# A change to a kernel

A Trainium2 kernel in raw Bass. Each change is traced through the code before it is run; then its result is given, and at the end why.

## The inputs

From the reference program:

~~~python
kernel_name = 'mk_decoder_preln_d1_seqx_r4_e38f59'
~~~

The reference program's inputs, by name, type and shape:

~~~text
x: float32 [2, 1024, 256]
ctx_1024: float32 [2, 154, 256]
mask_BxS2_ik0: int32 [2, 154]
L0_attn_norm_w: float32 [256]
L0_attn_in_w: float32 [1288, 256]
L0_attn_conv_w: float32 [768, 4]
L0_attn_conv_b: float32 [768]
L0_attn_dt_bias: float32 [8]
L0_attn_A_log: float32 [8]
L0_attn_D_param: float32 [8]
L0_attn_gnorm_w: float32 [512]
L0_attn_out_w: float32 [256, 512]
L0_attn_scorer_w1: float32 [64, 256]
L0_attn_scorer_w2: float32 [1, 64]
L0_attn_summ_w: float32 [64, 256]
L0_attn_q_w: float32 [64, 256]
L0_attn_k_w: float32 [64, 64]
L0_attn_v_w: float32 [256, 64]
L0_attn_gate_w: float32 [256, 512]
L0_xattn_q_w: float32 [256, 256]
L0_xattn_q_b: float32 [256]
L0_xattn_k_w: float32 [256, 256]
L0_xattn_k_b: float32 [256]
L0_xattn_v_w: float32 [256, 256]
L0_xattn_v_b: float32 [256]
L0_ffn_Wr: float32 [8, 256]
L0_ffn_br: float32 [8]
L0_ffn_W1: float32 [8, 1024, 256]
L0_ffn_b1: float32 [8, 1024]
L0_ffn_W2: float32 [8, 256, 1024]
L0_ffn_b2: float32 [8, 256]
~~~

## The kernel

This version passes the check below. Parts that the changes do not touch are left out, as marked.

~~~python
from contextlib import ExitStack
import numpy as np
import concourse.bass as bass
from concourse import mybir
F32 = mybir.dt.float32
I32 = mybir.dt.int32
BF16 = mybir.dt.bfloat16
ALU = mybir.AluOpType
ACT = mybir.ActivationFunctionType
AX = mybir.AxisListType.X
ds = bass.ds
P = 128
EPS = 1e-5
NEG = -1e30
B, T, D = 2, 1024, 256
NT = B * T // P
TB = T // P
KD = D // P
DI, NS, H, HP = 512, 128, 8, 64
# ... lines 20 to 23 left out
POOL, SD = 50, 64
LK, XH, HD = 154, 16, 16
KT = 32
KM = LK - KT
GH, NG = 4, 4
# ... lines 29 to 57 left out
def build(nc, a, out):
    x_flat = a["x"].rearrange("b t d -> (b t) d")
    out_flat = out.rearrange("b t d -> (b t) d")
    with ExitStack() as ctx:
        def sb(name, shape, dt=F32):
            return ctx.enter_context(nc.sbuf_tensor(name, shape, dt))
# ... lines 64 to 75 left out
        banks = ctx.enter_context(nc.psum_tensor("banks", [P, 8, 512], F32))
        bank = [banks[:, i, :] for i in range(8)]
# ... lines 78 to 81 left out
        featT = sb("featT", [P, KD, B * T])
# ... lines 83 to 122 left out
        ident = sb("ident", [P, P])
# ... lines 124 to 137 left out
        nrm = sb("nrm", [P, 6, NT])
        dts = sb("dts", [P, 8, NT * H])
        ssq = sb("ssq", [P, 4, NT])
        eps_col = sb("eps_col", [P, 1])
# ... lines 142 to 157 left out
        GREATER_AT = [sum(TB - m for m in range(k)) * P for k in range(TB + 1)]
        greater = cut([GREATER_AT[TB] // 2]).bitcast(BF16)
        onehot = cut([NT, POOL])
        pool_tokT = cut([B, KD, POOL])
        pool_rows = wk_pad[:, 0, :].rearrange("p (b d) -> p b d", b=B)
        GW = D + POOL
        side_w = cut([KD, B, GW])
        vals = cut([B, 2 * D])
# ... lines 166 to 174 left out
        wq_dense = cut([KD, D])
        vbias = cut([B, POOL])
# ... lines 177 to 210 left out
        pos_i = sb("pos_i", [P, POOL], I32)
        pos = sb("pos", [P, POOL])
# ... lines 213 to 216 left out
        pos_void = sb("pos_void", [P, POOL])
        mean_s = sb("mean_s", [P, B, 2])
        red = sb("red", [P, 3, 2])
        VOID = 4096.0
        hrow = ybuf[:, 2 * FF:2 * FF + 2 * D].rearrange("p (a d) -> p a d", a=2)
        VAL_BANK = (2, 7)
# ... lines 223 to 228 stand in the diff
        max_cols = neg_max.rearrange("p (g h c) -> p g h c", g=NG, h=GH)
        prob_t = prob_t.rearrange("p (g n) -> p g n", g=NG)
        st4 = ybuf[:, (XH + NG) * P:(XH + NG) * P + 4 * D].rearrange("p (a d) -> p a d", a=4)
        head_o = ybuf[:, (XH + NG) * P + 2 * D:(XH + NG) * P + 4 * D].rearrange("p (a d) -> p a d", a=2)
        bias_cols = sb("bias_cols", [P, 2, NG])
# ... lines 234 to 241 left out
        def parts(v, *shapes):
            at_, out_ = 0, []
            for shape in shapes:
                n = int(np.prod(shape))
                w = v[:, at_:at_ + n]
# ... lines 247 to 251 left out
                at_ += n
# ... lines 253 to 265 left out
        attnT, gate_t, upd, logit = parts(prob_b[:, :], [2, 2 * P], [2, D], [2, 2 * D], [2, 2 * POOL])
# ... lines 267 to 282 left out
        S = sem
        N_SMALL = 8
        @block.sync
        def _(sp):
# ... lines 287 to 311 left out
            def load_cum(t, p, wait):
# ... lines 313 to 315 left out
                sp.dma_start(cum_all[:, p, :, :].rearrange("p h n -> p (h n)"),
                             cum_dram[ds(row, 1), :].broadcast_to([P, H * P])).then_inc(S(f"cum_loaded{p}"), 16)
# ... lines 318 to 355 left out
            for n, name in enumerate(("q_b", "k_b")):
                sp.dma_start(bias_rows[:, n, :, 0:HD], a[name].rearrange("(g h d) -> g h d", g=NG, h=GH)).then_inc(S("x_w_loaded"), 16)
# ... lines 358 to 367 left out
            for t in range(NT):
                if t == NT - 1:
                    sp.wait_ge(S("q_mm"), NT)
# ... lines 371 to 378 left out
        def _(pool):
            pool.memset(ones[:, :], 1.0).then_inc(pool_once, reached("ones_set"))
            pool.memset(ident[:, :], 0.0).then_inc(pool_once, reached("mask_init"))
# ... lines 382 to 390 left out
            pool.iota(pos_i[:, :], pattern=[[1, POOL]], base=0, channel_multiplier=0).then_inc(pool_once, reached("pos_set"))
# ... lines 392 to 404 left out
            def decay_state(t):
# ... lines 406 to 408 left out
                pool.tensor_tensor(sv, sv, heads(dec[:, ds(t * H, H)], HP), ALU.mult).then_inc(S("state_decayed"), 1)
            def sum_squares(t, p):
                pool.wait_ge(S("sq_ready"), t + 1)
                pool.tensor_tensor(sq[:, p, 0:2, :], sq[:, p, 0:2, :], sq[:, p, 2:4, :], ALU.add).then_inc(S("sq_part"), 1)
                pool.wait_ge(S("sq_part"), t + 1)
                pool.tensor_tensor(sq[:, p, 0, :], sq[:, p, 0, :], sq[:, p, 1, :], ALU.add).then_inc(S("sq_summed"), 1)
# ... lines 415 to 439 left out
            pool.memset(bias_rows[:, 1, :, HD + 1:HD + 2], -4.0).then_inc(pool_once, reached("bias_rows_cleared_1"))
            pool.wait_ge(S("x_w_loaded"), 16 * 9)
            pool.memset(wk_pad, 0.0).then_inc(S("pads_zero"), 1)
            pool.wait_ge(S("pads_zero"), 1)
            pool.tensor_copy(wk_pad.rearrange("p k (h c) -> p (k h) c", c=32)[:, :, 0:HD],
                             wk_dense.rearrange("p k (h d) -> p (k h) d", d=HD)).then_inc(S("pads_ready"), 1)
            for b in range(B):
                pool.tensor_copy(tail_ctx[:, b, :, :].rearrange("p k (r c) -> p k r c", c=KT),
                                 ctxT[:, b, :, KM:LK].unsqueeze(2).broadcast_to([P, KD, GH, KT])).then_inc(S("pads_ready"), 1)
            pool.memset(v_tail, 0.0).then_inc(S("pads_zero"), 1)
            pool.memset(v_main, 0.0).then_inc(S("pads_zero"), 1)
            pool.wait_ge(S("pads_zero"), 3)
            pool.memset(v_main[:, :, :, HD:HD + 1], 1.0).then_inc(S("pads_zero"), 1)
            pool.memset(key_tail, 0.0).then_inc(S("pads_zero"), 1)
            pool.wait_ge(S("pads_zero"), 5)
            for h in range(GH):
# ... lines 456 to 458 left out
                pool.memset(v_tail[r, :, :, 32 * h + HD:32 * h + HD + 1], 1.0).then_inc(S("v_ones_set"), 1)
            pool.wait_ge(S("v_ones_set"), GH)
# ... lines 461 to 472 left out
            pool.wait_ge(S("keys_masked"), 16 * B * GH)
            for h in range(GH):
                r = slice(32 * h, 32 * h + 32)
                if h:
                    pool.wait_ge(S("key_tail_ready"), h)
                pool.tensor_copy(key_tail[r, :, :, 32 * h:32 * h + KT], keys[r, :, :, KM:LK]).then_inc(S("key_tail_ready"), 1)
            pool.wait_ge(S("key_tail_ready"), GH)
            AHEAD = 4
            def add_y(n):
                xv = xres[:, 2 * n:2 * n + 2, :].rearrange("p a d -> p (a d)")
                pool.tensor_tensor(xv, xv, y_tok[:, 2 * n:2 * n + 2, :].rearrange("p a d -> p (a d)"), ALU.add).then_inc(S("res_y_added"), 1)
# ... lines 484 to 489 left out
            for n in range(NT // 2):
                pool.wait_ge(S("upd_ready"), n + 1)
                pool.wait_ge(S("res_y_added"), n + 1)
                xv = xres[:, 2 * n:2 * n + 2, :].rearrange("p a d -> p (a d)")
                pool.tensor_tensor(xv, xv, upd[:, n % 2, :], ALU.add).then_inc(S("x1_ready"), 1)
                if n + AHEAD < NT // 2:
                    add_y(n + AHEAD)
                if n == 4:
                    pool.wait_ge(S("select_mm"), B)
                    pool.wait_ge(S("res_y_added"), NT // 2)
                    pool.memset(ybuf[:, NG * P:3 * NG * P], 0.0).then_inc(S("pads_zero"), 1)
# ... lines 501 to 533 left out
        def _(act):
# ... lines 535 to 544 left out
            def row_sd(part, tiles):
                r = slice(tiles[0], tiles[-1] + 1)
                act.wait_ge(dve_once, at(f"ln_var_{part}"))
                act.activation(nrm[:, 0, r], mv[:, r, 1], ACT.Sqrt, bias=eps_col[:, :]).then_inc(act_once, reached(f"ln_sd_{part}"))
                act.wait_ge(dve_once, at(f"rms_var_{part}"))
                act.activation(nrm[:, 2, r], nrm[:, 1, r], ACT.Sqrt, bias=eps_col[:, :]).then_inc(act_once, reached(f"rms_sd_{part}"))
            def keep_turned(n):
                act.wait_ge(S("xn_turned"), n + 1)
                for k in range(KD):
                    i = act.activation(featT[:, k, 2 * n * P:(2 * n + 2) * P], in_bank("t", n)[:, k * D:(k + 1) * D], ACT.Identity,
                                       scale=norm_w[:, k:k + 1])
                i.then_inc(S("xnT_ready"), 1)
            def keep_x(n):
# ... lines 558 to 562 left out
                act.activation(raws[j][:, f, TAPS - 1:], in_bank("x", n)[:, :], ACT.Copy).then_inc(S("raw_ready"), 1)
# ... lines 564 to 566 left out
                act.activation(conv[:, f, :], raws[j][:, f, 0:BLK], ACT.Identity, bias=conv_b[:, f:f + 1],
                               scale=conv_w[:, f, 0:1]).then_inc(S("tap0_ready"), 1)
                if j == 0:
                    act.activation(raws[1][:, f, 0:TAPS - 1], raws[0][:, f, BLK:BLK + TAPS - 1], ACT.Copy).then_inc(S("past_kept"), 1)
# ... lines 571 to 577 left out
            def keep_dt_rows():
                act.wait_ge(pe_once, at("dt_mm"))
                act.activation(dt_rows, in_bank("d", 0)[:, :], ACT.Copy).then_inc(act_once, reached("dt_rows_kept"))
            def soft_plus():
                act.wait_ge(dve_once, at("dt_abs"))
                act.activation(dt_exp, dt_neg, ACT.Exp).then_inc(act_once, reached("dt_e"))
                act.activation(a_log[:, :], a_log[:, :], ACT.Exp).then_inc(act_once, reached("a_exp"))
                act.wait_ge(act_once, at("dt_e"))
                act.activation(dt_exp, dt_exp, ACT.Ln, bias=1.0).then_inc(act_once, reached("dt_ln"))
            def keep_nat():
                act.wait_ge(pe_once, at("nat_turned"))
                act.activation(w_nat[0:SD, :, :].rearrange("p a n -> p (a n)"), in_bank("n", 0)[0:SD, :], ACT.Copy).then_inc(act_once, reached("nat_kept"))
# ... lines 590 to 596 left out
            def decay_matrix(t, p):
                act.wait_ge(S("clamped"), t + 1)
                act.activation(lmat[:, p, :, :], lmat[:, p, :, :], ACT.Exp, scale=-1.0).then_inc(S("decay_mat"), 1)
# ... lines 600 to 629 left out
            act.activation(w_sk[0:SD, :], bank[7][0:SD, 0:D], ACT.Copy).then_inc(act_once, reached("w_sk_kept"))
            act.wait_ge(pe_once, at("w_valT_mm"))
            act.activation(w_valT.rearrange("p k n -> p (k n)"), bank[5][:, :], ACT.Copy).then_inc(act_once, reached("w_valT_kept"))
            decay_matrix(0, 0)
            act.wait_ge(dve_once, at("wend_diff"))
            act.activation(wend, wend, ACT.Exp).then_inc(act_once, reached("wend_exp"))
            act.activation(dec, dec, ACT.Exp).then_inc(act_once, reached("dec_exp"))
            act.activation(ecum_rows, cum_rows, ACT.Exp).then_inc(act_once, reached("ecum_exp"))
# ... lines 638 to 646 left out
            def scale_rows(t):
                i = ds(t, 1)
                act.activation(xres[:, i, :].rearrange("p a d -> p (a d)"), xres[:, i, :].rearrange("p a d -> p (a d)"), ACT.Identity,
                               bias=nrm[:, 2, i], scale=nrm[:, 1, i]).then_inc(S("res_added"), 1)
            act.wait_ge(pe_once, at("w_key_mm"))
            act.activation(w_key.rearrange("p k n -> p (k n)"), bank[6][:, :], ACT.Copy).then_inc(act_once, reached("w_key_kept"))
            act.wait_ge(pe_once, at("w_vgate_mm"))
            act.activation(w_vgate.rearrange("p k n -> p (k n)"), bank[4][:, :], ACT.Copy).then_inc(act_once, reached("w_vgate_kept"))
            act.wait_ge(pe_once, at("w_val_mm"))
            act.activation(w_val.rearrange("p k n -> p (k n)"), bank[7][:, :], ACT.Copy).then_inc(act_once, reached("w_val_kept"))
# ... lines 657 to 678 left out
            act.activation(ssq[:, 0, NT - 1:NT], bank[7][:, D:D + 1], ACT.Copy).then_inc(S("out_kept"), 1)
            def scale_y(b):
                for t in range(b * TB + 1, (b + 1) * TB, 2):
                    act.activation(y_tok[:, t, :], y_tok[:, t, :], ACT.Identity, scale=ssq[:, 1, t:t + 1]).then_inc(S("y_odd"), 1)
            def keep_yT(n):
                act.wait_ge(S("y_turned"), n + 1)
                act.activation(featT[:, :, 2 * n * P:(2 * n + 2) * P].rearrange("p k (t n) -> p t k n", t=2),
                               bank[n % 4][:, :].rearrange("p (t k n) -> p t k n", t=2, k=KD), ACT.Copy).then_inc(S("yT_act"), 1)
# ... lines 687 to 689 left out
            def tanh_scores(b):
                act.wait_ge(S("score_mm"), b + 1)
                for j in range(2):
                    i = act.activation(sig[:, b * T + j * BLK:b * T + (j + 1) * BLK], bank[(6, 0)[b] + j][:, :], ACT.Tanh, scale=0.5)
                i.then_inc(S("score_tanh"), 1)
            act.wait_ge(S("out_kept"), NT + 1)
            act.activation(ssq[:, 1, :], ssq[:, 0, :], ACT.Sqrt, bias=eps_col[:, :], scale=1.0 / DI).then_inc(act_once, reached("gn_sd"))
# ... lines 697 to 707 left out
            def keep_rows(b):
                act.wait_ge(S("select_mm"), b + 1)
                act.activation(pool_rows[0:POOL, b, :], bank[4 + b][0:POOL, P:P + D], ACT.Copy).then_inc(act_once, reached(f"pool_rows_{b + 1}"))
            def keep_pool(b):
                act.wait_ge(pe_once, at(f"pool_turned_{b + 1}"))
                act.activation(pool_tokT[:, b, :, :], bank[4 + b][:, 3 * P:4 * P].rearrange("p (k n) -> p k n", k=KD)[:, :, 0:POOL], ACT.Copy
                               ).then_inc(S("pool_tokT_ready"), 1)
            def keep_sides(b):
                act.wait_ge(S("key_mm"), b + 1)
                act.activation(side_w[:, :, b, D:GW], bank[4 + b][:, P:2 * P].rearrange("p (k n) -> p k n", k=KD)[:, :, 0:POOL], ACT.Copy,
                               scale=0.25).then_inc(S("side_ready"), 1)
# ... lines 719 to 726 stand in the diff
            act.activation(bias_cols[:, 1, :], bank[5][:, BIAS_AT + NG:BIAS_AT + 2 * NG], ACT.Copy, scale=0.25).then_inc(act_once, reached("bias_ready_2"))
            act.wait_ge(act_once, at("bias_ready_2"))
            for g in range(NG):
                act.wait_ge(S("keys_mm"), g + 1)
                act.activation(keys[:, :, g, :], bank[6 + g % 2][:, 0:B * LK].rearrange("p (b n) -> p b n", b=B), ACT.Identity,
                               bias=bias_cols[:, 1, g:g + 1], scale=0.25).then_inc(S("keys_ready"), 1)
            act.wait_ge(dve_once, at("mask_row_ready"))
            act.wait_ge(S("keys_ready"), NG)
            for b in range(B):
                for h in range(GH):
                    act.dma_start(keys[32 * h + HD:32 * h + HD + 1, b, :, :], mask_row[:, b * LK:(b + 1) * LK].unsqueeze(1).broadcast_to([1, NG, LK])
                                  ).then_inc(S("keys_masked"), 16)
            keep_rows(0)
            keep_pool(0)
# ... lines 741 to 755 stand in the diff
                    act.wait_ge(S("upd_ready"), n)
                x0 = 2 * (n % 3)
                act.activation(gate_t, banks[:, x0:x0 + 2, 0:D], ACT.Tanh, scale=0.5).then_inc(S("gate_tanh"), 1)
            def row_sd2(b):
                r = slice(b * TB, (b + 1) * TB)
                act.wait_ge(S("ln_agg"), NT + (b + 1) * TB)
                act.activation(nrm[:, 0, r], mv[:, r, 1], ACT.Sqrt, bias=eps_col[:, :]).then_inc(act_once, reached(f"ln2_sd_{b + 1}"))
            def norm_pair(n):
                act.wait_ge(S("ln2_cols"), 1)
                for t in (2 * n, 2 * n + 1):
                    i = act.activation(st4[:, t % GT, :], xres[:, t, :], ACT.Identity, bias=nrm[:, 1, t:t + 1], scale=nrm[:, 0, t:t + 1])
                i.then_inc(S("ln2_ready"), 1)
# ... lines 768 to 774 stand in the diff
                    act.wait_ge(S("ln2_turned"), t - 3)
                act.activation(hrow[:, t % 2, :], xres[:, t, :], ACT.Identity, bias=nrm[:, 1, t:t + 1], scale=nrm[:, 0, t:t + 1]
                               ).then_inc(S("ln2_ready"), 1)
            def keep_tile(t):
                act.wait_ge(S("ln2_turned"), t - 1)
                if t >= 7:
# ... lines 781 to 813 stand in the diff
                act.wait_ge(S("tail_mm"), t + 1)
                act.activation(prob_t, bank[5][:, :].rearrange("p (g n) -> p g n", g=NG), ACT.Exp).then_inc(S("prob_t_ready"), 1)
            def keep_o(t):
                act.wait_ge(S("pv_mm"), t + 1)
                if t:
# ... lines 819 to 829 stand in the diff
                    act.wait_ge(S("route_mm"), t - 1)
                act.activation(xcT[:, t % 2, :, :], bank[7][:, D:2 * D].rearrange("p (k n) -> p k n", k=KD), ACT.Copy).then_inc(S("x3T_ready"), 1)
            for t in range(NT):
                if t + 2 < NT:
                    keep_q_rows(t + 2)
# ... lines 835 to 838 left out
                if t + 2 < NT:
                    keep_q(t + 2)
# ... lines 841 to 847 left out
            act.activation(red[:, 0, 0:1], eps_col[:, :], ACT.Sqrt)
            keep_tokens(NT - 2)
            act.wait_ge(dve_once, at("ln3_var"))
            act.activation(nrm[:, 0, :], mv[:, :, 1], ACT.Sqrt, bias=eps_col[:, :]).then_inc(act_once, reached("ln3_sd"))
# ... lines 852 to 854 left out
            def relu_half(n, p, used=True):
# ... lines 856 to 859 left out
                for f in range(4, 8):
                    i = act.activation(hidT[:, p, f, :], bank[2 * p + 1][:, (f - 4) * P:(f - 3) * P], ACT.Relu, bias=b1_cols[:, ds(e * NFF + f, 1)])
                i.then_inc(S("hT_half_b"), 1)
            def stage_up(n, p, used=True):
# ... lines 864 to 866 left out
                act.activation(w1_now[1][p], w1[:, ds(e, 1), 1, :].rearrange("p a f -> p (a f)"), ACT.Copy).then_inc(S("w1_now_b"), 1)
# ... lines 868 to 885 left out
        def _(dve):
            dve.memset(eps_col[:, :], EPS).then_inc(dve_once, reached("eps_set"))
# ... lines 888 to 892 left out
            def row_columns(part, tiles):
# ... lines 894 to 898 left out
                dve.tensor_copy(nrm[:, 5, r], mv[:, r, 0]).then_inc(dve_once, reached(f"ln_var_{part}"))
                dve.wait_ge(act_once, at(f"ln_sd_{part}"))
                dve.reciprocal(nrm[:, 0, r], nrm[:, 0, r]).then_inc(dve_once, reached(f"rstd_1_{part}"))
                dve.wait_ge(dve_once, at(f"rstd_1_{part}"))
                dve.tensor_tensor(nrm[:, 1, r], mv[:, r, 1], nrm[:, 0, r], ALU.mult).then_inc(dve_once, reached(f"rstd_2_{part}"))
                dve.wait_ge(dve_once, at(f"rstd_2_{part}"))
                dve.tensor_tensor(nrm[:, 1, r], nrm[:, 1, r], nrm[:, 0, r], ALU.mult).then_inc(dve_once, reached(f"rms_var_{part}"))
                dve.wait_ge(act_once, at(f"rms_sd_{part}"))
                dve.reciprocal(nrm[:, 3, r], nrm[:, 2, r]).then_inc(dve_once, reached(f"rstd_3_{part}"))
                dve.wait_ge(dve_once, at(f"rstd_3_{part}"))
                dve.tensor_tensor(nrm[:, 3, r], nrm[:, 3, r], nrm[:, 0, r], ALU.mult).then_inc(dve_once, reached(f"rstd_4_{part}"))
                dve.wait_ge(dve_once, at(f"rstd_4_{part}"))
            def norm_rows(tiles):
                for t in tiles:
                    if t >= XG and t % 2 == 0:
                        dve.wait_ge(S("xn_turned"), (t - XG) // 2 + 1)
                    dve.tensor_scalar(xn[:, t % XG, :], xres[:, t, :], nrm[:, 5, t:t + 1], nrm[:, 3, t:t + 1],
                                      ALU.subtract, ALU.mult).then_inc(S("xn_ready"), 1)
            def residual_columns(tiles):
                r = slice(tiles[0], tiles[-1] + 1)
                dve.tensor_scalar(nrm[:, 1, r], nrm[:, 0, r], 1.0, None, ALU.add).then_inc(S("res_cols"), 1)
                dve.scalar_tensor_tensor(nrm[:, 2, r], nrm[:, 5, r], -1.0, nrm[:, 0, r], ALU.mult, ALU.mult).then_inc(S("res_cols"), 1)
# ... lines 921 to 929 left out
            def dt_raws():
# ... lines 931 to 936 left out
                dve.tensor_scalar(dt_neg, dt_raw, -1.0, None, ALU.mult).then_inc(dve_once, reached("dt_steps_1"))
# ... lines 938 to 940 left out
            def dt_steps():
                dve.wait_ge(act_once, at("dt_ln"))
                dve.tensor_tensor(dt_v, dt_pos, dt_exp, ALU.add).then_inc(dve_once, reached("dt_sum"))
                dve.wait_ge(dve_once, at("dt_sum"))
                dve.wait_ge(act_once, at("a_exp"))
                dve.scalar_tensor_tensor(th(dta), th(dt_v), -1.0, a_log[:, :].unsqueeze(1).broadcast_to([P, NT, H]),
                                         ALU.mult, ALU.mult).then_inc(dve_once, reached("dt_ready"))
            def decays():
# ... lines 949 to 954 left out
                dve.tensor_tensor(wend, dec, cum, ALU.subtract).then_inc(dve_once, reached("wend_diff"))
# ... lines 956 to 983 left out
            def finish_decays():
# ... lines 985 to 987 left out
                dve.tensor_tensor(wend, wend, dt_v, ALU.mult).then_inc(dve_once, reached("decay_ready"))
                dve.wait_ge(dve_once, at("decay_ready"))
            def chunk_sides(t, p, wait):
# ... lines 991 to 996 left out
                dve.tensor_tensor(gmat[:, p, :], bank[1][:, P:2 * P], tri_le[:, :], ALU.mult).then_inc(S("g_ready"), 1)
# ... lines 998 to 1003 left out
            def sum_y(t, p, first=False):
# ... lines 1005 to 1014 left out
                dve.tensor_tensor(yv, yv, INTRA_BANK[p].rearrange("p (k n) -> p k n", k=NZ), ALU.add).then_inc(S("intra_added"), 1)
            def add_state(t):
                dve.wait_ge(S("state_mm"), t + 1)
                dve.wait_ge(S("state_decayed"), t + 1)
                dve.tensor_tensor(state, state, bank[6][:, :], ALU.add).then_inc(S("state_added"), 1)
            def gate(t, p, wait):
# ... lines 1021 to 1029 left out
                dve.tensor_tensor(gated[:, p, :, :], y_in[:, p, :, :], zsT[:, :, ds(t * P, P)], ALU.mult).then_inc(S("gated_ready"), 1)
# ... lines 1031 to 1049 left out
            dve.tensor_copy(scorer_w2b[:, :], scorer_w2[:, 0:1].broadcast_to([P, P])).then_inc(dve_once, reached("w2b_ready"))
            dve.wait_ge(pool_once, at("pos_set"))
            dve.tensor_copy(pos[:, :], pos_i[:, :])
            dve.tensor_scalar(pos_void[:, :], pos_i[:, :], -VOID, None, ALU.add).then_inc(dve_once, reached("pos_ready"))
# ... lines 1054 to 1060 left out
            def scale_y(b):
                for t in range(b * TB, (b + 1) * TB, 2):
                    dve.tensor_scalar(y_tok[:, t, :], y_tok[:, t, :], ssq[:, 1, t:t + 1], None, ALU.mult).then_inc(S("y_even"), 1)
# ... lines 1064 to 1078 left out
            def half_plus(b):
                dve.wait_ge(S("score_tanh"), b + 1)
                sv = sig[:, b * T:(b + 1) * T]
                dve.tensor_scalar(sv, sv, 0.5, 0.5, ALU.mult, ALU.add).then_inc(S("sig_ready"), 1)
# ... lines 1083 to 1090 left out
            def rank_tile(b, k):
# ... lines 1092 to 1095 left out
                at_ = GREATER_AT[k]
# ... lines 1097 to 1102 left out
            def place_tokens(b):
# ... lines 1104 to 1114 left out
                dve.tensor_tensor(onehot[:, r, :], pos_void[:, :].unsqueeze(1).broadcast_to([P, TB, POOL]),
                                  rank[:, r].unsqueeze(2).broadcast_to([P, TB, POOL]), ALU.is_equal).then_inc(S("onehot_ready"), 1)
# ... lines 1117 to 1119 left out
                dve.tensor_scalar(mean_s[:, b, 0:1], mean_s[:, b, 1:2], 0.5, None, ALU.mult).then_inc(S("mean_ready"), 1)
            def keep_values(b):
                if b == 0:
                    dve.wait_ge(S("v_ones_set"), GH)
                dve.wait_ge(S("val_x_mm"), 2 * b + 1)
                dve.tensor_tensor(v_main[0:KM, b, :, 0:HD], bank[6][0:KM, 0:D].rearrange("p (h d) -> p h d", d=HD),
                                  v_b[0:KM, :].rearrange("p (h d) -> p h d", d=HD), ALU.add).then_inc(S("v_main_ready"), 1)
                dve.wait_ge(S("val_x_mm"), 2 * b + 2)
                for h in range(GH):
                    r = slice(32 * h, 32 * h + 32)
                    i = dve.tensor_tensor(v_tail[r, b, :, 32 * h:32 * h + HD],
                                          bank[7][r, 0:D].rearrange("p (g h d) -> p g h d", g=NG, h=GH)[:, :, h, :],
                                          v_b[r, :].rearrange("p (g h d) -> p g h d", g=NG, h=GH)[:, :, h, :], ALU.add)
# ... lines 1133 to 1135 left out
            dve.tensor_scalar(mask_row[:, :], mask_i[:, :], 0.0, NEG, ALU.is_gt, ALU.mult).then_inc(dve_once, reached("mask_row_ready"))
# ... lines 1137 to 1147 left out
            keep_values(1)
            dve.wait_ge(S("mean_ready"), B)
            def soften_start(n):
                b, x0 = n // (NT // 2 // B), 2 * (n % 3)
                lv = logit[:, n % 2, :].rearrange("p (i n) -> p i n", i=2)
# ... lines 1153 to 1177 stand in the diff
                for t in (2 * n, 2 * n + 1):
                    dve.bn_stats(stats[:, t, :], xres[:, t, :]).then_inc(S("bn_done"), 1)
            def row_vars2(n):
                dve.wait_ge(S("bn_done"), NT + 2 * n + 2)
                for t in (2 * n, 2 * n + 1):
                    dve.bn_aggr(mv[:, t, :], stats[:, t, :]).then_inc(S("ln_agg"), 1)
            def row_cols2(b):
                r = slice(b * TB, (b + 1) * TB)
                dve.wait_ge(act_once, at(f"ln2_sd_{b + 1}"))
                dve.reciprocal(nrm[:, 0, r], nrm[:, 0, r]).then_inc(S("rstd2_ready"), 1)
                dve.wait_ge(S("rstd2_ready"), b + 1)
                dve.scalar_tensor_tensor(nrm[:, 1, r], mv[:, r, 0], -1.0, nrm[:, 0, r], ALU.mult, ALU.mult).then_inc(S("ln2_cols"), 1)
            soften_start(0)
            soften_end(0)
            for n in range(NT // 2):
# ... lines 1193 to 1196 left out
                if n:
                    row_stats2(n - 1)
                if n + 1 < NT // 2:
                    soften_end(n + 1)
                if n:
                    row_vars2(n - 1)
# ... lines 1203 to 1210 stand in the diff
                    dve.wait_ge(S("max_turned"), t)
                g0, n = MAX_PARTS[half]
                for_part = max_cols[:, g0:g0 + n, :, HD + 1]
                dve.tensor_reduce(for_part.rearrange("p g h -> p h g"), quad[:, :, 0:n * LK].rearrange("p h (g n) -> p h g n", g=n), AX, ALU.max
                                  ).then_inc(S("score_max"), 1)
            def add_max(t):
                dve.wait_ge(S("max_turned"), t + 1)
                q = qT[:, t % 3, :, :].rearrange("p g n -> p (g n)")
                dve.tensor_tensor(q, q, bank[7][:, :], ALU.add).then_inc(S("qmax_ready"), 1)
# ... lines 1220 to 1222 left out
            def weigh(t):
# ... lines 1224 to 1226 left out
                dve.reciprocal(xinv[:, p, :], ov[:, :, HD]).then_inc(S("x_inv"), 1)
                dve.wait_ge(S("x_inv"), t + 1)
                if t >= 2:
                    dve.wait_ge(S("x2_ready"), t - 1)
                dve.tensor_tensor(head_o[:, p, :].rearrange("p (h d) -> p h d", d=HD), ov[:, :, 0:HD],
# ... lines 1232 to 1237 stand in the diff
                dve.wait_ge(S("bn_done"), 2 * NT + t + 1)
                i = dve.bn_aggr(mv[:, t, :], stats[:, t, :]).then_inc(S("ln_agg"), 1)
                if t == NT - 1:
                    dve.wait_ge(S("ln_agg"), 3 * NT)
# ... lines 1242 to 1245 left out
                dve.tensor_scalar(xc[:, t % 2, :], xres[:, t, :], mv[:, t, 0:1], None, ALU.subtract).then_inc(S("x3_ready"), 1)
            def keep_logits(t):
                dve.wait_ge(S("route_mm"), t + 1)
                dve.wait_ge(S("hT_ready"), min(t + 6, NT - 2))
# ... lines 1250 to 1282 left out
            dve.reciprocal(mv[:, :, 1], nrm[:, 0, :]).then_inc(dve_once, reached("ln3_rstd"))
# ... lines 1284 to 1328 left out
            dve.tensor_scalar(held[:, :, 1, :], in_block, place_f, None, ALU.mult).then_inc(dve_once, reached("held_ready"))
# ... lines 1330 to 1338 left out
            dve.tensor_scalar(take_i, found, -1.0, 0.0, ALU.add, ALU.max).then_inc(S("route_step"), 1)
            links[0] += 1
            dve.scalar_tensor_tensor(put_i, found, -1.0, nowhere, ALU.add, ALU.add).then_inc(S("route_step"), 1)
# ... lines 1342 to 1367 left out
            def finish(n):
# ... lines 1369 to 1380 left out
                dve.tensor_tensor(yo[:, p, :], yo[:, p, :], bank[4 + p][:, 0:D], ALU.add).then_inc(S("yo_ready"), 1)
# ... lines 1382 to 1400 left out
        def _(pe):
# ... lines 1402 to 1417 left out
            def turn_pair(n):
                for t in (2 * n, 2 * n + 1):
                    pe.wait_ge(S("xn_ready"), t + 1)
                    for k in range(KD):
                        m = pe.transpose(in_bank("t", n)[:, k * D + (t % 2) * P:k * D + (t % 2 + 1) * P],
                                         xn[:, t % XG, k * P:(k + 1) * P], ident[:, :])
                m.then_inc(S("xn_turned"), 1)
# ... lines 1425 to 1455 left out
            def keep_busy(b, count):
                for _ in range(count):
                    pe.matmul(bank[b][:, 0:P], ones[:, :], ident[:, :], start=True, stop=True)
# ... lines 1459 to 1608 left out
            def select(b):
                pe.wait_ge(S("onehot_ready"), b + 1)
                for k in range(TB):
                    m = pe.matmul(bank[4 + b][0:POOL, P:P + D], onehot[:, b * TB + k, :], y_tok[:, b * TB + k, :],
                                  start=(k == 0), stop=(k == TB - 1))
                m.then_inc(S("select_mm"), 1)
            def turn_pool(b):
                pe.wait_ge(act_once, at(f"pool_rows_{b + 1}"))
                for c in range(KD):
                    m = pe.transpose(bank[4 + b][:, 3 * P + 64 * c:3 * P + 64 * c + POOL], pool_rows[0:POOL, b, c * P:(c + 1) * P], ident[0:POOL, 0:POOL])
                m.then_inc(pe_once, reached(f"pool_turned_{b + 1}"))
            def memory_sides(b):
                pe.wait_ge(act_once, at("w_val_kept"))
                pe.wait_ge(S("pool_tokT_ready"), b + 1)
                for m_ in range(KD):
                    for k in range(KD):
                        m = pe.matmul(bank[4 + b][:, P + 64 * m_:P + 64 * m_ + POOL], w_key[:, k, m_ * P:(m_ + 1) * P],
                                      pool_tokT[:, b, k, :], start=(k == 0), stop=(k == KD - 1))
# ... lines 1627 to 1634 stand in the diff
                    pe.wait_ge(S("keys_ready"), g - 1)
                for k in range(KD):
                    m = pe.matmul(bank[6 + g % 2][:, 0:B * LK].rearrange("p (b n) -> p b n", b=B), wk_pad[:, k, g * P:(g + 1) * P], ctxT[:, :, k, :],
                                  start=(k == 0), stop=(k == KD - 1))
                m.then_inc(S("keys_mm"), 1)
            def values_of(b):
                pe.wait_ge(S("keys_ready"), NG)
# ... lines 1642 to 1650 left out
            for n in range(2):
                m = pe.transpose(bank[5][:, BIAS_AT + n * NG:BIAS_AT + (n + 1) * NG], bias_rows[:, n, :, :].rearrange("g h c -> g (h c)"), ident[0:NG, 0:NG])
# ... lines 1653 to 1672 left out
            def head(n):
                b, x0 = n // (NT // 2 // B), 2 * (n % 3)
                pe.wait_ge(S("side_ready"), B + b + 1)
                if n >= 3:
                    pe.wait_ge(S("gate_tanh"), n - 2)
                for i in range(2):
                    for k in range(KD):
# ... lines 1680 to 1699 stand in the diff
                pe.wait_ge(S("ln2_ready"), t - 1)
                if t >= 7:
                    pe.wait_ge(S("x3T_ready"), t - 6)
                for k in range(KD):
                    m = pe.transpose(bank[7][:, D + k * P:D + (k + 1) * P], hrow[:, t % 2, k * P:(k + 1) * P], ident[:, :])
                m.then_inc(S("ln2_turned"), 1)
            def retrieve(n):
                b, x0 = n // (NT // 2 // B), 2 * (n % 3)
                pe.wait_ge(S("attnT_ready"), n + 1)
                pe.wait_ge(S("vals_ready"), b + 1)
# ... lines 1710 to 1718 stand in the diff
            select(1)
            pe.wait_ge(S("vals_ready"), 1)
            head(1)
            turn_pool(1)
            pe.wait_ge(S("v_main_ready"), B)
            pe.wait_ge(S("v_tail_ready"), B)
            memory_sides(1)
# ... lines 1726 to 1747 stand in the diff
                    pe.wait_ge(S("head_o_ready"), t - 3)
                if t:
                    pe.wait_ge(S("qT_ready"), t)
                for g in range(NG):
                    m = pe.transpose(bank[4][:, g * P:(g + 1) * P], q_rows[:, g * P:(g + 1) * P], ident[:, :])
                m.then_inc(S("q_mm"), 1)
            def scores(t, half):
                if half == 0:
                    pe.wait_ge(S("qT_ready"), t + 1)
# ... lines 1757 to 1761 left out
                for i in range(n):
                    for h in range(GH):
                        r = slice(32 * h, 32 * h + 32)
                        m = pe.matmul(quad[:, h, i * LK:(i + 1) * LK], qT[r, t % 3, g0 + i, :], keys[r, t // TB, g0 + i, :],
                                      start=True, stop=True)
                m.then_inc(S("score_x_mm"), 1)
            def turn_max(t):
                pe.wait_ge(S("score_max"), 2 * t + 2)
                if t:
                    pe.wait_ge(S("qmax_ready"), t)
                if t >= 4:
                    pe.wait_ge(S("logits_ready"), t - 3)
                if t:
                    pe.wait_ge(S("hT_ready"), min(t + 2, NT - 2))
                for g in range(NG):
                    m = pe.transpose(bank[7][:, g * P:(g + 1) * P], neg_max[:, g * P:(g + 1) * P], ident[:, :])
                m.then_inc(S("max_turned"), 1)
            def scores_by_key(t):
                pe.wait_ge(S("qmax_ready"), t + 1)
# ... lines 1781 to 1794 left out
            def weigh(t):
# ... lines 1796 to 1799 left out
                for g in range(NG):
                    pe.matmul(bank[6][:, g * P:(g + 1) * P], v_tail[:, t // TB, g, :], prob_t[:, g, :], start=(g == 0), stop=False,
                              skip_group_check=True)
                for g in range(NG):
                    for h in range(GH):
                        m = pe.matmul(bank[6][32 * h:32 * h + 32, g * P:(g + 1) * P], v_main[0:KM, t // TB, GH * g + h, :],
                                      prob_m[0:KM, h, g, :], start=False, stop=True, skip_group_check=True)
                m.then_inc(S("pv_mm"), 1)
            def turn_tokens(t):
                pe.wait_ge(S("x3_ready"), t + 1)
                pe.wait_ge(S("qmax_ready"), min(t + 4, NT))
                pe.wait_ge(S("logits_ready"), t)
                for k in range(KD):
                    m = pe.transpose(bank[7][:, D + k * P:D + (k + 1) * P], xc[:, t % 2, k * P:(k + 1) * P], ident[:, :])
# ... lines 1814 to 1821 left out
            def turn_out(t):
                pe.wait_ge(S("oT_ready"), t + 1)
                pe.wait_ge(S("qT_ready"), min(t + 4, NT))
                if t:
                    pe.wait_ge(S("head_o_ready"), t)
# ... lines 1827 to 1840 stand in the diff
                if t >= 3:
                    turn_tokens(t - 3)
                if t + 2 < NT:
                    query_rows(t + 2)
                if t:
# ... lines 1846 to 1848 left out
                if t + 2 < NT:
                    turn_queries(t + 2)
# ... lines 1851 to 1867 left out
            keep_busy(2, 16)
# ... lines 1869 to 1959 left out
~~~

## The check

Each version is built for the chip and then run in the instruction-level simulator with its race detector on. The run must end, and the outputs must be finite and agree with the reference within bounds. A version can fail by a data race, a semaphore race, a deadlock, NaN or inf, wrong values, a read of memory that it has not written, or a refusal by the build. The simulator fills memory that was never written with NaN and refuses most reads of bytes that still belong to an earlier tile.

## Change 1, to the kernel above

~~~diff
--- before.py
+++ after.py
@@ -223,6 +223,8 @@
         BIAS_AT = 400
         place[0] = qT_at
         qT = cut([3, NG, P])
+        def Q_BANK(t):
+            return bank[5] if t < 2 else bank[7]
         assert place[0] <= qT_at + B * T
         prob_m = prob_b[:, 0:XH * P].rearrange("p (h g n) -> p h g n", h=GH, g=NG)
         oT, neg_max, q_rows, prob_t = (ybuf[:, i * NG * P:(i + 1) * NG * P] for i in range(4))
@@ -719,8 +721,9 @@
                 act.wait_ge(S("val_mm"), b + 1)
                 act.wait_ge(S("mean_ready"), b + 1)
                 for j in range(2):
-                    i = act.activation(vals[0:POOL, b, j * D:(j + 1) * D], bank[VAL_BANK[b]][0:POOL, j * D:(j + 1) * D], ACT.Identity,
-                                       scale=mean_s[0:POOL, b, j:j + 1])
+                    for r in (slice(0, POOL), slice(HP, HP + POOL)):
+                        i = act.activation(vals[r, b, j * D:(j + 1) * D], bank[VAL_BANK[b]][r, j * D:(j + 1) * D], ACT.Identity,
+                                           scale=mean_s[r, b, j:j + 1])
                 i.then_inc(S("vals_ready"), 1)
             act.wait_ge(pe_once, at("bias_turned"))
             act.activation(bias_cols[:, 0, :], bank[5][:, BIAS_AT:BIAS_AT + NG], ACT.Copy).then_inc(act_once, reached("bias_ready_1"))
@@ -741,15 +744,16 @@
             keep_sides(0)
             keep_rows(1)
             def exp_logits(n):
-                act.wait_ge(S("logit_shifted"), n + 1)
-                act.activation(logit[:, n % 2, :], logit[:, n % 2, :], ACT.Exp).then_inc(S("logit_exp"), 1)
+                act.wait_ge(S("logit_min"), n + 1)
+                for i in range(2):
+                    lv = logit[:, n % 2, i * POOL:(i + 1) * POOL]
+                    m = act.activation(lv, lv, ACT.Exp, bias=red[:, 0, i:i + 1], scale=-1.0)
+                m.then_inc(S("logit_exp"), 1)
             def keep_attnT(n):
                 act.wait_ge(S("attn_turned"), n + 1)
                 if n >= 2:
                     act.wait_ge(S("gate_mm"), n - 1)
-                x0 = 2 * (n % 3)
-                act.activation(attnT[0:POOL, n % 2, :].rearrange("p (i n) -> p i n", i=2), banks[0:POOL, x0:x0 + 2, 320:320 + P], ACT.Copy
-                               ).then_inc(S("attnT_ready"), 1)
+                act.activation(attnT[0:HP + POOL, n % 2, 0:P], bank[2 * (n % 3)][0:HP + POOL, 320:320 + P], ACT.Copy).then_inc(S("attnT_ready"), 1)
             def tanh_gates(n):
                 act.wait_ge(S("gate_mm"), n + 1)
                 if n:
@@ -768,7 +772,7 @@
             def keep_pair(n):
                 act.wait_ge(S("ln2_turned"), n + 1)
                 act.activation(featT[:, :, 2 * n * P:(2 * n + 2) * P].rearrange("p k (t n) -> p t k n", t=2),
-                               bank[7][:, :].rearrange("p (t k n) -> p t k n", t=2, k=KD), ACT.Copy).then_inc(S("hT_ready"), 1)
+                               banks[:, 6:8, D:2 * D].rearrange("p t (k n) -> p t k n", k=KD), ACT.Copy).then_inc(S("hT_ready"), 1)
             def norm_tile(t):
                 act.wait_ge(S("ln2_cols"), t // TB + 1)
                 if t >= 6:
@@ -781,33 +785,33 @@
                     act.wait_ge(S("route_mm"), t - 6)
                 act.activation(featT[:, :, t * P:(t + 1) * P], bank[7][:, D:2 * D].rearrange("p (k n) -> p k n", k=KD), ACT.Copy
                                ).then_inc(S("hT_ready"), 1)
+            def keep_q_rows(t):
+                act.wait_ge(S("q_rows_mm"), t + 1)
+                if t:
+                    act.wait_ge(S("q_mm"), t)
+                act.activation(q_rows.rearrange("p (h c) -> p h c", c=32)[:, :, 0:HD], Q_BANK(t)[:, 0:D].rearrange("p (h d) -> p h d", d=HD), ACT.Copy
+                               ).then_inc(S("q_rows_ready"), 1)
+            def keep_q(t):
+                act.wait_ge(S("q_mm"), t + 1)
+                for g in range(NG):
+                    m = act.activation(qT[:, t % 3, g, :], bank[4][:, g * P:(g + 1) * P], ACT.Identity, bias=bias_cols[:, 0, g:g + 1])
+                m.then_inc(S("qT_ready"), 1)
             exp_logits(0)
             keep_pool(1)
             keep_sides(1)
             for n in range(NT // 2):
                 if n:
                     tanh_gates(n - 1)
+                keep_attnT(n)
+                if n + 1 < NT // 2:
+                    exp_logits(n + 1)
                 if n == 5:
                     row_sd2(0)
-                if n >= 6:
-                    norm_pair(n - 6)
-                keep_attnT(n)
-                if n >= 6:
-                    keep_pair(n - 6)
-                if n + 1 < NT // 2:
-                    exp_logits(n + 1)
-            tanh_gates(NT // 2 - 1)
-            def keep_q_rows(t):
-                act.wait_ge(S("q_rows_mm"), t + 1)
-                if t:
-                    act.wait_ge(S("q_mm"), t)
-                act.activation(q_rows.rearrange("p (h c) -> p h c", c=32)[:, :, 0:HD], bank[7][:, 0:D].rearrange("p (h d) -> p h d", d=HD), ACT.Copy
-                               ).then_inc(S("q_rows_ready"), 1)
-            def keep_q(t):
-                act.wait_ge(S("q_mm"), t + 1)
-                for g in range(NG):
-                    m = act.activation(qT[:, t % 3, g, :], bank[4][:, g * P:(g + 1) * P], ACT.Identity, bias=bias_cols[:, 0, g:g + 1])
-                m.then_inc(S("qT_ready"), 1)
+                    act.activation(nrm[:, 5, 0:1], eps_col[:, :], ACT.Exp)
+                if n == 6:
+                    norm_pair(0)
+                if n == 7:
+                    keep_pair(0)
             def exp_scores(t):
                 act.wait_ge(S("main_mm"), t + 1)
                 act.activation(prob_m[0:KM, :, :, :].rearrange("p h g n -> p h (g n)"), quad[0:KM, :, :], ACT.Exp).then_inc(S("prob_m_ready"), 1)
@@ -819,11 +823,16 @@
                     act.wait_ge(S("o_turned"), t)
                 act.activation(oT, bank[6][:, :], ACT.Copy).then_inc(S("oT_ready"), 1)
             act.wait_ge(S("pads_zero"), 6)
-            for t in range(2):
-                keep_q_rows(t)
-                keep_q(t)
+            keep_q_rows(0)
+            norm_pair(1)
+            tanh_gates(NT // 2 - 1)
+            keep_q(0)
+            keep_pair(1)
+            keep_q_rows(1)
+            keep_q(1)
             norm_tile(4)
             row_sd2(1)
+            act.activation(nrm[:, 5, 0:1], eps_col[:, :], ACT.Exp)
             def keep_tokens(t):
                 act.wait_ge(S("x3_turned"), t + 1)
                 if t >= 2:
@@ -1153,25 +1162,23 @@
                 dve.wait_ge(S("logit_mm"), n + 1)
                 if n >= 2:
                     dve.wait_ge(S("attn_turned"), n - 1)
-                dve.tensor_tensor(lv, banks[:, x0:x0 + 2, D:GW], vbias[:, b:b + 1, :].broadcast_to([P, 2, POOL]), ALU.add
-                                  ).then_inc(S("soften_step"), 1)
-                dve.wait_ge(S("soften_step"), 4 * n + 1)
-                dve.tensor_reduce(red[:, 0, :], lv, AX, ALU.max).then_inc(S("soften_step"), 1)
-                dve.wait_ge(S("soften_step"), 4 * n + 2)
-                dve.tensor_tensor(lv, lv, red[:, 0, :].unsqueeze(2).broadcast_to([P, 2, POOL]), ALU.subtract).then_inc(S("logit_shifted"), 1)
+                dve.scalar_tensor_tensor(lv, banks[:, x0:x0 + 2, D:GW], -1.0, vbias[:, b:b + 1, :].broadcast_to([P, 2, POOL]), ALU.mult, ALU.subtract
+                                         ).then_inc(S("soften_step"), 1)
+                dve.wait_ge(S("soften_step"), 3 * n + 1)
+                dve.tensor_reduce(red[:, 0, :], lv, AX, ALU.min).then_inc(S("logit_min"), 1)
             def soften_end(n):
                 lv = logit[:, n % 2, :].rearrange("p (i n) -> p i n", i=2)
                 dve.wait_ge(S("logit_exp"), n + 1)
                 dve.tensor_reduce(red[:, 1, :], lv, AX, ALU.add).then_inc(S("soften_step"), 1)
-                dve.wait_ge(S("soften_step"), 4 * n + 3)
+                dve.wait_ge(S("soften_step"), 3 * n + 2)
                 dve.reciprocal(red[:, 2, :], red[:, 1, :]).then_inc(S("soften_step"), 1)
-                dve.wait_ge(S("soften_step"), 4 * n + 4)
+                dve.wait_ge(S("soften_step"), 3 * n + 3)
                 dve.tensor_tensor(lv, lv, red[:, 2, :].unsqueeze(2).broadcast_to([P, 2, POOL]), ALU.mult).then_inc(S("attn_ready"), 1)
             def gate_values(n):
                 dve.wait_ge(S("gate_tanh"), n + 1)
                 if n >= 2:
                     dve.wait_ge(S("x1_ready"), n - 1)
-                dve.scalar_tensor_tensor(upd[:, n % 2, :], gate_t.rearrange("p i d -> p (i d)"), 1.0, bank[6][:, :], ALU.add, ALU.mult
+                dve.scalar_tensor_tensor(upd[:, n % 2, :].rearrange("p (i d) -> p i d", i=2), gate_t, 1.0, banks[:, 6:8, 0:D], ALU.add, ALU.mult
                                          ).then_inc(S("upd_ready"), 1)
             def row_stats2(n):
                 dve.wait_ge(S("x1_ready"), n + 1)
@@ -1203,8 +1210,6 @@
                 if n == 5:
                     row_cols2(0)
             gate_values(NT // 2 - 1)
-            row_stats2(NT // 2 - 1)
-            row_vars2(NT // 2 - 1)
             def max_scores(t, half):
                 dve.wait_ge(S("score_x_mm"), 2 * t + half + 1)
                 if t:
@@ -1232,6 +1237,8 @@
                                   xinv[:, p, :].unsqueeze(2).broadcast_to([P, XH, HD]), ALU.mult).then_inc(S("head_o_ready"), 1)
             dve.wait_ge(S("pads_zero"), 6)
             max_scores(0, 0)
+            row_stats2(NT // 2 - 1)
+            row_vars2(NT // 2 - 1)
             max_scores(0, 1)
             add_max(0)
             def center(t):
@@ -1627,8 +1634,9 @@
                 m.then_inc(S("key_mm"), 1)
                 for j, w in enumerate((w_val, w_vgate)):
                     for k in range(KD):
-                        m = pe.matmul(bank[VAL_BANK[b]][0:POOL, j * D:(j + 1) * D], pool_tokT[:, b, k, :], w[:, k, :],
-                                      start=(k == 0), stop=(k == KD - 1))
+                        for i in range(2):
+                            m = pe.matmul(bank[VAL_BANK[b]][HP * i:HP * i + POOL, j * D:(j + 1) * D], pool_tokT[:, b, k, :], w[:, k, :],
+                                          start=(k == 0), stop=(k == KD - 1))
                 m.then_inc(S("val_mm"), 1)
             def keys_of(g):
                 if g >= 2:
@@ -1680,20 +1688,31 @@
                         m = pe.matmul(bank[x0 + i][:, 0:GW], featT[:, k, (2 * n + i) * P:(2 * n + i + 1) * P], side_w[:, k, b, :],
                                       start=(k == 0), stop=False, skip_group_check=True)
                 m.then_inc(S("logit_mm"), 1)
+            def query_rows(t):
+                if t >= 2:
+                    pe.wait_ge(S("qmax_ready"), t - 1)
+                if t:
+                    pe.wait_ge(S("q_rows_ready"), t)
+                else:
+                    pe.wait_ge(S("gate_tanh"), NT // 2 - 2)
+                pe.wait_ge(S("hT_ready"), t - 1 if t >= 4 else t // 2 + 1)
+                for k in range(KD):
+                    m = pe.matmul(Q_BANK(t)[:, 0:D], featT[:, k, t * P:(t + 1) * P], wq_dense[:, k, :], start=(k == 0), stop=(k == KD - 1))
+                m.then_inc(S("q_rows_mm"), 1)
             def turn_attn(n):
                 pe.wait_ge(S("attn_ready"), n + 1)
                 x0 = 2 * (n % 3)
-                for i in range(2):
-                    m = pe.matmul(bank[x0 + i][0:POOL, 320:320 + P], logit[:, n % 2, i * POOL:(i + 1) * POOL], ident[:, :],
-                                  start=False, stop=False, skip_group_check=True)
-                m.then_inc(S("attn_turned"), 1)
+                pe.matmul(bank[x0][0:HP, 320:320 + P], logit[:, n % 2, 0:HP], ident[:, :],
+                          start=False, stop=False, skip_group_check=True)
+                pe.matmul(bank[x0][HP:HP + POOL, 320:320 + P], logit[:, n % 2, POOL:2 * POOL], ident[:, :],
+                          start=False, stop=False, skip_group_check=True).then_inc(S("attn_turned"), 1)
             def turn_pair(n):
                 pe.wait_ge(S("ln2_ready"), n + 1)
                 if n:
                     pe.wait_ge(S("hT_ready"), n)
                 for t in (2 * n, 2 * n + 1):
                     for k in range(KD):
-                        m = pe.transpose(bank[7][:, (t % 2) * D + k * P:(t % 2) * D + (k + 1) * P],
+                        m = pe.transpose(bank[6 + t % 2][:, D + k * P:D + (k + 1) * P],
                                          st4[:, t % GT, k * P:(k + 1) * P], ident[:, :])
                 m.then_inc(S("ln2_turned"), 1)
             def turn_tile(t):
@@ -1710,9 +1729,11 @@
                 if n:
                     pe.wait_ge(S("upd_ready"), n)
                 for i in range(2):
-                    at_ = attnT[0:POOL, n % 2, i * P:(i + 1) * P]
-                    pe.matmul(bank[x0 + i][:, 0:D], at_, vals[0:POOL, b, D:2 * D], start=False, stop=True, skip_group_check=True)
-                    m = pe.matmul(bank[6][:, i * D:(i + 1) * D], at_, vals[0:POOL, b, 0:D], start=True, stop=True)
+                    r = slice(HP * i, HP * i + POOL)
+                    pe.matmul(bank[x0 + i][:, 0:D], attnT[r, n % 2, 0:P], vals[r, b, D:2 * D], start=False, stop=True, skip_group_check=True)
+                for i in range(2):
+                    r = slice(HP * i, HP * i + POOL)
+                    m = pe.matmul(bank[6 + i][:, 0:D], attnT[r, n % 2, 0:P], vals[r, b, 0:D], start=True, stop=True)
                 m.then_inc(S("gate_mm"), 1)
             pe.wait_ge(S("score_tanh"), B)
             head(0)
@@ -1726,22 +1747,13 @@
             pe.wait_ge(S("vals_ready"), B)
             for n in range(NT // 2):
                 turn_attn(n)
-                if n >= 6:
-                    turn_pair(n - 6)
                 if n + 2 < NT // 2:
                     head(n + 2)
+                if n == NT // 2 - 1:
+                    query_rows(0)
                 retrieve(n)
-            pe.wait_ge(S("pads_zero"), 6)
-            pe.wait_ge(S("key_tail_ready"), GH)
-            def query_rows(t):
-                if t >= 2:
-                    pe.wait_ge(S("qmax_ready"), t - 1)
-                if t:
-                    pe.wait_ge(S("q_rows_ready"), t)
-                pe.wait_ge(S("hT_ready"), t - 1 if t >= 4 else 2)
-                for k in range(KD):
-                    m = pe.matmul(bank[7][:, 0:D], featT[:, k, t * P:(t + 1) * P], wq_dense[:, k, :], start=(k == 0), stop=(k == KD - 1))
-                m.then_inc(S("q_rows_mm"), 1)
+                if n == NT // 2 - 2:
+                    turn_pair(0)
             def turn_queries(t):
                 pe.wait_ge(S("q_rows_ready"), t + 1)
                 if t >= 4:
@@ -1827,14 +1839,19 @@
                 for g in range(NG):
                     m = pe.transpose(bank[4][:, g * P:(g + 1) * P], oT[:, g * P:(g + 1) * P], ident[:, :])
                 m.then_inc(S("o_turned"), 1)
-            for t in range(2):
-                query_rows(t)
-                turn_queries(t)
+            turn_queries(0)
+            turn_pair(1)
+            query_rows(1)
             pe.wait_ge(S("gate_tanh"), NT // 2)
             scores(0, 0)
+            turn_queries(1)
+            pe.wait_ge(S("q_rows_ready"), 2)
+            keep_busy(5, 4)
             scores(0, 1)
+            pe.wait_ge(S("upd_ready"), NT // 2)
+            pe.wait_ge(S("hT_ready"), 2)
             turn_max(0)
-            pe.wait_ge(S("upd_ready"), NT // 2)
+            pe.wait_ge(S("key_tail_ready"), GH)
             for t in range(NT):
                 if t + 1 < NT:
                     scores(t + 1, 0)
~~~

### Trace

1. Hunks in order.
 - `Q_BANK(t)`: bank 5 for t < 2, else bank 7.
 - `vals`: also written on partitions 64:114.
 - `exp_logits`: two ACTIVATEs, bias `red[:, 0, i]`, scale -1, wait `logit_min`. `keep_attnT`: one copy of 114 partitions from one bank.
 - `keep_pair`: reads `banks[:, 6:8, D:2 * D]`.
 - ACT loop: reordered, with dummy Exp writes to `nrm[:, 5, 0:1]`; then the reordered ACT prologue to the query phase.
 - DVE softmax: negated logits, min reduce, `soften_step` three per n. `gate_values` reads `banks[:, 6:8, 0:D]`. `row_stats2(7)` and `row_vars2(7)` move behind `max_scores(0, 0)`.
 - PE: `val` matmuls doubled at column 64; `query_rows` moved up; `turn_attn` into one bank; `turn_pair` into `bank[6 + t % 2][:, D:]`; `retrieve` into banks 6 and 7; loop and prologue reordered; `pads_zero` wait dropped, `key_tail_ready` wait moved.

2. Value matmuls. Outputs at partitions 0:50 and 64:114 of one bank interleave two open groups over k. Does the second `start=True` clear the first's bits? The Trainium skill's PSUM page gives the zero region as bank × written quadrants: quadrants 0-1 against 2-3. They are disjoint. `mean_s[:, b, 0:1]` is written on all partitions by the DVE. Closed.

3. Softmax arithmetic. `lv = x * -1 - vbias`; min of that is -max; `exp(-lv + min)` equals exp(logit - max). Counts: start(0) brings `soften_step` to 1 (wait 1), end(0) to 2 (wait 2) and 3 (wait 3); start(1) to 4 = 3*1+1; n = 7 ends at 24. Could start(n+1) overwrite `red[:, 0]` under `exp_logits(n)`? The `soften_end(n)` before it waits `logit_exp >= n + 1`, raised by the second ACTIVATE. Closed. The STT takes one PSUM input, which is legal.

4. `turn_attn`. `head` with `start` at k = 0 clears the bits of all 128 partitions and sets columns 0:306. Columns 320:448 are clear, so the `start=False` matmuls overwrite. The first has 64 stationary columns and fills partitions 0:64; the second fills 64:114. `keep_attnT` reads 0:114, all written. Is partition 50:64 junk harmful? `retrieve` uses 0:50 and 64:114 only. Row tiles 0 and 64 go to banks x0 and x0+1, then 6 and 7, so two row tiles never meet in one bank. Closed.

5. Dropped waits. Do `scores(0, 0)` reads of `keys` still follow the mask DMAs? Pool passes `wait_ge(S("keys_masked"), 16 * B * GH)` and `key_tail_ready` before its sixth `pads_zero` memset (wk_pad, v_tail, v_main, ones, key_tail, ybuf: 6). ACT waits `pads_zero` 6 before `keep_q_rows(0)`; PE waits `q_rows_ready` and `qT_ready`. Closed by that chain.

6. Bank 5. `query_rows(0)` overwrites it; the last user is `head(5)`, x0 = 4. The wait `gate_tanh >= 6` means `tanh_gates(5)` has read banks 4 and 5. `query_rows(1)` waits `q_rows_ready` 1; `keep_busy(5, 4)` follows `q_rows_ready` 2. Closed.

7. Deadlock. PE n = 6: `retrieve(6)`, `turn_pair(0)` waits `ln2_ready` 1 from ACT n = 6, after `exp_logits(7)`, whose `logit_mm` 8 came at PE n = 5. PE n = 7: `query_rows(0)` waits `hT_ready` 1, given after `tanh_gates(6)` (gate_mm 7) and `keep_attnT(7)` (attn_turned 8, issued already). ACT tail: keep_q_rows(0), norm_pair(1), tanh_gates(7), keep_q(0), keep_pair(1), keep_q_rows(1) match PE turn_queries(0), turn_pair(1), query_rows(1). DVE `max_scores(0, 0)` needs `scores(0, 0)`, which precedes PE's later waits. No cycle in printed lines.

8. Banks 6 and 7, n = 6. `retrieve(6)` writes columns 0:256 of both and raises `gate_mm` to 7. Next on PE is `turn_pair(0)`: `pe.wait_ge(S("ln2_ready"), n + 1)` and, as n = 0, no other wait. It writes columns 256:512 of both banks. The reader of 0:256 is `gate_values(6)`, which waits `gate_tanh >= 7`. Does anything put it before or after the transposes? `tanh_gates(6)` waits only `gate_mm` 7 and `upd_ready` 6, neither of which covers `turn_pair(0)`; PE waits `upd_ready` 7 only inside `retrieve(7)`, after the transposes. So a PE write and a DVE read of the same bank and quadrants are unordered. Bytes differ, but the PSUM page says a collision is by bank × quadrant, disjoint columns included.

9. Same place, ACT against DVE. `keep_pair(0)` reads banks 6:8, columns 256:512, after `ln2_turned` 1; ACT reaches it right behind `tanh_gates(6)` and a 128-column `keep_attnT(7)`. `gate_values(6)`, 512 elements out of PSUM, starts on the same `gate_tanh` 7. No wait separates them. The PSUM page counts read against read as a collision too. A short copy against a long read makes real overlap plausible.

10. `retrieve(7)` against `keep_pair(0)`: PE passed `hT_ready` 1 in `query_rows(0)`. Closed. `turn_pair(1)` has `ln2_ready` 2 and `hT_ready` 1, but `gate_values(7)` reads the same banks after `tanh_gates(7)`; `upd_ready` 8 is awaited only before `turn_max(0)`. The gap repeats. `keep_pair(1)` against `gate_values(7)` is likewise unordered, with only `keep_q(0)` between.

11. Did the earlier layout have this? `turn_pair` used bank 7 and `retrieve` and `gate_values` bank 6, so transposes and gates never shared a bank. That separation is what the diff removes.

12. Other writes. `featT` tiles 0 to 3 are overwritten long after `head(0)` and `head(1)`. `st4` rows 2 and 3 are shared with `head_o`, whose writer waits on `o_turned`, after `turn_pair(1)` on PE. `nrm[:, 5, 0:1]` has no remaining printed reader. Closed.

13. Ranking. Byte ranges, counts and arithmetic hold. The one open fault is the unordered use of banks 6 and 7 by PE, ACT and DVE, first at `turn_pair(0)` and `keep_pair(0)` against `gate_values(6)`. It is missing order rather than certain overlap, and whether it is reported depends on the check working by bank, which its inclusion of bank conflicts suggests. The forecast is a PSUM bank conflict.

Verdict before the run: it fails with a data race (chance of passing: 40 in 100).

### Result

The version failed with a data race.

~~~text
PsumBankConflict: PSUM bank conflict (core 0): DVE READ(banks) and the earlier PE WRITE(banks) both use PSUM bank 6, partitions 0-31, and nothing orders them: the earlier instruction is PE instruction #826 and engine DVE is only synchronized with PE instructions through #824.
Prior Instruction I-6202 :  PE Matmult out=[dt.float32@banks_set+3456:[[4096, 128], [1, 128]]] in=[dt.float32@ident_set:[[128, 128], [1, 128]], dt.float32@ybuf_set+2688:[[4096, 128], [1, 128]]] start_tensor_calc=True stop_tensor_calc=True is_transpose=True tile_size=(128, 128) tile_position=(0, 0) 
Current Instruction I-2974 : DVE TensorScalarPtr wait:S[x1_ready]>=5 out=[dt.float32@prob_b_set+1024:[[2464, 128], [1, 512]]] in=[dt.float32@prob_b_set+512:[[2464, 128], [1, 512]], 1, dt.float32@banks_set+3072:[[4096, 128], [512, 2], [1, 256]]] op0=AluOpType.add reverse0=False op1=AluOpType.mult reverse1=False apply_transpose=False is_tensor_scalar_addr=False is_scalar_tensor_tensor=True is_tensor_tensor_scan=False negate_second_output=False  update:S[upd_ready]++1
~~~

## Trying a fix

Steps 8 to 10 found this. The DVE instruction I-2974, with `x1_ready` >= 5, is `gate_values(6)`; the PE transpose I-6202 into bank 6 is `turn_pair(0)`. Each `turn_pair` needs its preceding gate's `upd_ready`, 7 then 8; waiting there also orders both `keep_pair` reads.

~~~diff
--- before.py
+++ after.py
@@ -1709,4 +1709,5 @@
             def turn_pair(n):
                 pe.wait_ge(S("ln2_ready"), n + 1)
+                pe.wait_ge(S("upd_ready"), NT // 2 - 1 + n)
                 if n:
                     pe.wait_ge(S("hT_ready"), n)
~~~

The wait gives 7 for pair 0 and 8 for pair 1, so the transposes and the `keep_pair` copies behind `ln2_turned` follow the gate read. `gate_values(6)` needs `gate_mm` 7 and `gate_values(7)` needs 8, both raised earlier on PE, and the ACT tanh copies precede each `keep_pair`, so no printed cycle arises. The main risk is a hidden second conflict in the reordered prologue or in left-out waits. Chance of passing: 84 in 100.

The patched version passed the check.

The run confirms that the missing order was the fault, though the patched version was not run on a chip. The patch cures it: the wait is the one that `gate_values` calls for. Given up is the overlap of each pair's transposes with that read; the two-bank layout stays. The waits could also stand at the two `turn_pair` calls, and PE's own `upd_ready` wait before `turn_max(0)` is now redundant.

## Why change 1 failed

By the Trainium skill's PSUM page, two engines must be kept in order wherever they share a bank and a quadrant; disjoint columns do not help. Before the change `turn_pair` used bank 7, while `retrieve` and `gate_values` used bank 6. On a chip (not run), the page says that overlapping accesses of this kind raise `PSUM_COLLISION`, and that colliding readers mostly get wrong data.

The trace in hindsight. Step 8 decided it, naming this same pair and the missing wait.

Step 6 has a slip: "the last user is `head(5)`". `retrieve(5)` also writes `bank[x0 + i]`, which is bank 5 for i = 1, and `tanh_gates(5)` then reads it; the conclusion stands, since `gate_tanh` 6 follows both.

Step 3's order of `soften_end(n)` before the next start rests on left-out lines of the DVE loop, as step 12's `o_turned` wait rests on left-out lines of the DVE's `weigh`.

The result settles that the checker works by bank, the doubt left in step 13. The further pairs in steps 9 and 10 were not reported; by the code the patched version orders them: `turn_pair(1)` now waits for `upd_ready` 8, and each `keep_pair` waits for `ln2_turned`, which now comes after the gate read.

To carry over. When a change moves an access into other columns of a PSUM bank that another engine also uses, look for an order between the two accesses, two reads included, by bank and quadrant, not by column.
